# A change to a kernel

A Trainium2 kernel in raw Bass for eight cores. Each change is traced through the code before it is run; then its result is given, and at the end why.

## The inputs

From the reference program:

~~~python
kernel_name = 'mk_prb_d1_jaxref_2048_1448e3'
def setup_inputs(seed: int = 0):
    np.random.seed(seed)
    _w = jnp.asarray
    def _L0_attn_setup():
        import jax, jax.numpy as jnp
        import numpy as np
        B, T, D, S = (8, 4096, 2048, 64)
        key = jax.random.key(seed)
        ks = jax.random.split(key, 7)
        sd_in = 1.0 / np.sqrt(D)
        sd_s = 1.0 / np.sqrt(S)
        x = jax.random.normal(ks[0], (B, T, D), jnp.float32)
        Wa = jax.random.uniform(ks[1], (S, D), jnp.float32, -sd_in, sd_in)
        ba = jax.random.uniform(ks[2], (S,), jnp.float32, -sd_in, sd_in)
        Wb = jax.random.uniform(ks[3], (S, D), jnp.float32, -sd_in, sd_in)
        bb = jax.random.uniform(ks[4], (S,), jnp.float32, -sd_in, sd_in)
        Wout = jax.random.uniform(ks[5], (D, S), jnp.float32, -sd_s, sd_s)
        bout = jax.random.uniform(ks[6], (D,), jnp.float32, -sd_s, sd_s)
        return {'x': x, 'Wa': Wa, 'ba': ba, 'Wb': Wb, 'bb': bb, 'Wout': Wout, 'bout': bout}
    _L0_attn_in = _L0_attn_setup()
    def _L0_ffn_setup():
        import jax, jax.numpy as jnp
        import numpy as np
        B, S, D_IN, D_OUT = (4, 2048, 2048, 2048)
        EPS = 1e-10
        key = jax.random.key(seed)
        kx, kw, kb = jax.random.split(key, 3)
        x = jax.random.normal(kx, (B, S, D_IN), dtype=jnp.float32)
        weight = jax.random.normal(kw, (D_OUT, D_IN), dtype=jnp.float32) * 0.02
        bias = jax.random.normal(kb, (D_OUT,), dtype=jnp.float32) * 0.02
        return {'x': x, 'weight': weight, 'bias': bias}
    _L0_ffn_in = _L0_ffn_setup()
    _d = {
        "L0_attn_x": _L0_attn_in["x"],
        "L0_attn_Wa": _L0_attn_in["Wa"],
        "L0_attn_ba": _L0_attn_in["ba"],
        "L0_attn_Wb": _L0_attn_in["Wb"],
        "L0_attn_bb": _L0_attn_in["bb"],
        "L0_attn_Wout": _L0_attn_in["Wout"],
        "L0_attn_bout": _L0_attn_in["bout"],
        "L0_ffn_weight": _L0_ffn_in["weight"],
        "L0_ffn_bias": _L0_ffn_in["bias"],
    }
    _x0 = _d["L0_attn_x"]
    _d["L0_attn_x"] = jax.random.normal(jax.random.fold_in(jax.random.key(seed), 1), (8, 4096, 2048), dtype=_x0.dtype)
    del _x0
    return _d
~~~

## The kernel

This version passes the check below.

~~~python
import numpy as np
from contextlib import ExitStack
import concourse.bass as bass
import concourse.mybir as mybir
from concourse.bass_utils import run_bass_kernel_spmd
F32 = mybir.dt.float32
BF16 = mybir.dt.bfloat16
F16 = mybir.dt.float16
I32 = mybir.dt.int32
I16 = mybir.dt.int16
AF = mybir.ActivationFunctionType
OP = mybir.AluOpType
AX = mybir.AxisListType
T, D, S = 4096, 2048, 64
TT = 128
NT = T // TT
NCH = D // 128
NQ = 4
QW = D // NQ
NBANK = 6
NP = NT // 2
HD = D // 2
HC = NCH // 2
NSX = 6
MAGIC = 0x5F3759DF
INV_WN = 1.0 / (D * D)
EPS_W = 1e-10
EPS_LN = 1e-5
ABS_ACT = [c for c in range(NCH - 1) if c % 2 == 0]
ABS_DVE = [c for c in range(NCH - 1) if c % 2 == 1]
N_AA = len(ABS_ACT) + 2
N_AD = len(ABS_DVE) + 2
RND_DVE = [0, 4, 8, 12, 15]
RND_ACT = [c for c in range(NCH) if c not in RND_DVE]
PLAIN = ([(1, 2)] + [(0, q) for q in range(NQ)] + [(1, 0), (1, 1), (1, 3)]
         + [(2, q) for q in range(NQ)] + [(3, 2), (3, 3), (3, 0), (3, 1)])
NPL = len(PLAIN)
NFIRST = 7
PBANK = [6] + [i % NBANK for i in range(NPL - 1)]
SLOTS = [("X", "A11", "B11", None, 0, 0), ("Z", "A12", "B21", "ha0", 0, 0),
         ("X", "S2", "T2", None, 1, 0), ("Y", "S3", "T3", None, 1, 1),
         ("X", "S1", "T1", "hb1", 1, 1), ("Y", "A22", "T4", "hb0", 1, 0),
         ("X", "S4", "B22", "hd", 0, 1)]
NSL = 2 * len(SLOTS)
def unit_no(p, k):
    return NPL + NSL * (p - 2) + k + 1
def last_use(t):
    if t < 4:
        return 1 + max(i for i, (tt, _) in enumerate(PLAIN) if tt == t)
    return unit_no(t // 2, 3 if t % 2 == 0 else 11)
ORD = list(range(8)) + [t for n in range(4, NP) for t in (2 * n + 1, 2 * n)]
POS = {t: i for i, t in enumerate(ORD)}
TURNED = 6
def normed(t, half):
    return POS[t] + 1 if t < TURNED else TURNED + 2 * (POS[t] - TURNED) + half + 1
def build():
    nc = bass.Bass("TRN2", target_bir_lowering=False)
    x_d = nc.dram_tensor("x", [T, D], F32, kind="ExternalInput").ap()
    wt_d = nc.dram_tensor("wt", [D, D], F32, kind="ExternalInput").ap()
    wab_d = nc.dram_tensor("wab", [128, NCH * 128], F32, kind="ExternalInput").ap()
    bab_d = nc.dram_tensor("bab", [128, 1], F32, kind="ExternalInput").ap()
    wo_d = nc.dram_tensor("wo", [S, D], F32, kind="ExternalInput").ap()
    bo_d = nc.dram_tensor("bo", [1, D], F32, kind="ExternalInput").ap()
    bi_d = nc.dram_tensor("bi", [1, D], F32, kind="ExternalInput").ap()
    idn_d = nc.dram_tensor("idn", [128, 128], F16, kind="ExternalInput").ap()
    y_d = nc.dram_tensor("y", [T, D], F32, kind="ExternalOutput").ap()
    with ExitStack() as est:
        e = est.enter_context
        def sb(name, shape, dt):
            return e(nc.sbuf_tensor(name, shape, dt))
        def sem(name):
            return e(nc.semaphore(name))
        wbuf = sb("wbuf", [128, NCH * D], F32)
        wab = sb("wab_s", [128, NCH * 128], BF16)
        wocv = sb("wocv", [65, D], BF16)
        sx = sb("sx", [128, NSX * D], F32)
        xnT = sb("xnT", [128, 4 * D], F16)
        hA = sb("hA", [65, 4 * TT], BF16)
        hD = sb("hD", [128, 2 * TT], BF16)
        sa = sb("sa", [64, 2 * TT], F32)
        sb0 = sb("sb0", [64, 2 * TT], F32)
        hs = sb("hs", [64, 2 * TT], F32)
        h_in = sb("h_in", [64, 1], F32)
        bab = sb("bab_s", [128, 1], F32)
        sidn = sb("sidn", [128, 128], F16)
        ones = sb("ones", [128, 128], F32)
        acc = sb("acc", [128, N_AA + N_AD], F32)
        tot = sb("tot", [128, 1], F32)
        scl = sb("scl", [128, 1], F32)
        inv = sb("inv", [128, 1], F32)
        ninv = sb("ninv", [128, 1], F32)
        bst = sb("bst", [128, 2 * 24], F32)
        mv = sb("mv", [128, 4 * 2], F32)
        msq = sb("msq", [128, 2], F32)
        uu = sb("uu", [128, 2], F32)
        yr = sb("yr", [128, 4], F32)
        p1r = sb("p1r", [128, 4], F32)
        nmr = sb("nmr", [128, 4], F32)
        magic = sb("magic", [128, 2], I32)
        two_i = sb("two_i", [128, 2], I32)
        shi = sb("shi", [128, 2], I32)
        pu = e(nc.psum_tensor("pu", [128, NBANK * QW], F32))
        pt = e(nc.psum_tensor("pt", [128, QW], F32))
        pab = e(nc.psum_tensor("pab", [128, 512], F32))
        s_x = [sem(f"s_x{i}") for i in range(NSX)]
        s_st = [sem(f"s_st{i}") for i in range(NSX)]
        s_w = [sem(f"s_w{c}") for c in range(NCH)]
        s_wl = sem("s_wl")
        s_idn = sem("s_idn")
        s_bab = sem("s_bab")
        s_bo = sem("s_bo")
        s_bi = sem("s_bi")
        s_wabl = sem("s_wabl")
        s_wol = sem("s_wol")
        s_wo2 = sem("s_wo2")
        s_brow = sem("s_brow")
        s_ms = sem("s_ms")
        s_aa = sem("s_aa")
        s_ad = sem("s_ad")
        s_sum = sem("s_sum")
        s_inv = sem("s_inv")
        s_hrow = sem("s_hrow")
        s_rnd = sem("s_rnd")
        s_rnv = sem("s_rnv")
        s_tern = sem("s_tern")
        s_T = sem("s_T")
        s_S = sem("s_S")
        s_mv = sem("s_mv")
        s_stats = sem("s_stats")
        s_xnb = sem("s_xnb")
        s_tr = sem("s_tr")
        s_xnT = sem("s_xnT")
        s_dt = [sem(f"s_dt{h}") for h in range(2)]
        s_ab = sem("s_ab")
        s_tanh = sem("s_tanh")
        s_scan = sem("s_scan")
        s_hsb = sem("s_hsb")
        s_unit = sem("s_unit")
        s_ev = sem("s_ev")
        s_v = sem("s_v")
        block = e(nc.Block())
        ptr = pt[:, :].bitcast(F16)
        def wslot(c):
            return wbuf[:, c * D:(c + 1) * D]
        wh = wbuf[:, :].bitcast(F16)
        def wpart(c, lo, hi):
            return wh[:, 2 * D * c + lo:2 * D * c + hi]
        def wpair(c, lo, hi):
            return wh[:, 2 * D * c:2 * D * (c + 2)].rearrange(
                "p (c w) -> p c w", c=2)[:, :, lo:hi]
        wint = xnT[:, 3 * D:4 * D].bitcast(I16)
        wo2 = wpart(5, HD, D).bitcast(BF16)
        xnb = wpair(6, HD, D)
        def xs(t, lo=0, hi=D):
            return sx[:, (t % NSX) * D + lo:(t % NSX) * D + hi]
        def xT(t, lo=0, hi=D):
            return xnT[:, (t % 4) * D + lo:(t % 4) * D + hi]
        def bank(b):
            if b == NBANK:
                return pt[:, :]
            return pu[:, b * QW:(b + 1) * QW]
        def sfac(n, i):
            c = {1: 0, 2: 1, 3: 2, 4: 3 + n % 2}[i]
            return wpart(c, HD, D)
        def left(p, name, c):
            if name == "A11":
                return xT(2 * p, 128 * c, 128 * (c + 1))
            if name == "A12":
                return xT(2 * p, HD + 128 * c, HD + 128 * (c + 1))
            if name == "A22":
                return xT(2 * p + 1, HD + 128 * c, HD + 128 * (c + 1))
            return sfac(p, int(name[1]))[:, 128 * c:128 * (c + 1)]
        def right(name, c, h):
            slot, lo = {"B11": (0, 0), "B21": (HC, 0), "B22": (HC, HD),
                        "T1": (0, D), "T2": (0, D + HD),
                        "T3": (HC, D), "T4": (HC, D + HD)}[name]
            return wpart(slot + c, lo + h * QW, lo + (h + 1) * QW)
        def slot_bank(p, k):
            x0, z0 = (0, 4) if p % 2 == 0 else (4, 0)
            return {"X": x0, "Y": 2, "Z": z0}[SLOTS[k // 2][0]] + k % 2
        def target(p, k):
            _, _, _, _, tile, half = SLOTS[k // 2]
            return 2 * p + tile, half * HD + (k % 2) * QW
        @block.sync
        def _(sync):
            def load(t):
                if t >= NSX:
                    sync.wait_ge(s_st[t % NSX], 32 * (t // NSX))
                sync.dma_start(out=xs(t), in_=x_d[TT * t:TT * (t + 1), :]
                               ).then_inc(s_x[t % NSX], 16)
            def store(t, lo, hi, evicted, inc=16):
                sync.wait_ge(s_ev, evicted)
                sync.dma_start(out=y_d[TT * t:TT * (t + 1), lo:hi], in_=xs(t, lo, hi)
                               ).then_inc(s_st[t % NSX], 16)
            def turn(t):
                sync.wait_ge(s_unit, last_use(t - 4))
                for half in range(2):
                    sync.wait_ge(s_xnb, normed(t, half))
                    sync.dma_start_transpose(
                        out=xT(t, half * HD, (half + 1) * HD).rearrange(
                            "p (c w) -> p c w", c=HC),
                        in_=xnb[:, half, :]).then_inc(s_dt[half], 16)
            load(0)
            load(1)
            for c in range(NCH - 1):
                sync.dma_start(out=wslot(c),
                               in_=wt_d[128 * c:128 * (c + 1), :]
                               ).then_inc(s_w[c], 16)
            c = NCH - 1
            sync.dma_start(out=wbuf[:, c * D:c * D + HD],
                           in_=wt_d[128 * c:128 * (c + 1), 0:HD]).then_inc(s_w[c], 16)
            sync.dma_start(out=wbuf[:, c * D + HD:(c + 1) * D],
                           in_=wt_d[128 * c:128 * (c + 1), HD:D]).then_inc(s_wl, 16)
            load(2)
            load(3)
            sync.wait_ge(s_brow, 1)
            load(4)
            load(5)
            for t in range(4):
                store(t, 0, HD, last_use(t))
                store(t, HD, D, last_use(t))
                if t == 1:
                    load(6)
                    load(7)
                if t == 2:
                    turn(6)
            turn(7)
            for p in range(2, NP):
                m = p + 2
                a, b = 2 * p, 2 * p + 1
                if m < NP:
                    load(2 * m + 1)
                    load(2 * m)
                store(a, 0, HD, unit_no(p, 3))
                store(b, HD, D, unit_no(p, 9))
                if m < NP:
                    turn(2 * m + 1)
                store(b, 0, HD, unit_no(p, 11))
                if m < NP:
                    turn(2 * m)
                if p + 1 < NP:
                    store(a, HD, D, unit_no(p, 13))
                else:
                    store(a, HD, HD + QW, unit_no(p, 12))
                    store(a, HD + QW, D, unit_no(p, 13))
            for i in range(NSX):
                tiles = len(range(i, NT, NSX))
                more = 16 if i == (NT - 2) % NSX else 0
                sync.wait_ge(s_st[i], 32 * tiles + more)
        @block.scalar
        def _(scalar):
            scalar.dma_start(out=sidn[:, :], in_=idn_d[:, :]).then_inc(s_idn, 16)
            scalar.dma_start(out=bab[:, :], in_=bab_d[:, :]).then_inc(s_bab, 16)
            scalar.dma_start(out=xs(4)[64:65, :], in_=bo_d[:, :]).then_inc(s_bo, 16)
            scalar.dma_start(out=xs(5)[64:65, :], in_=bi_d[:, :]).then_inc(s_bi, 16)
            def norm(t):
                scalar.wait_ge(s_stats, POS[t] + 1 if t >= TURNED or t in (2, 3) else
                               t // 2 * 2 + 2)
                if t == 3:
                    scalar.wait_ge(s_tern, NCH + 1)
                elif 4 <= t < TURNED:
                    scalar.wait_ge(s_unit, last_use(t - 4))
                i = t % 4
                if t < TURNED:
                    scalar.activation(xT(t), xs(t), AF.Identity, bias=nmr[:, i:i + 1],
                                      scale=yr[:, i:i + 1]).then_inc(s_xnb, 1)
                    return
                if POS[t] == TURNED:
                    scalar.wait_ge(s_T, 8)
                    scalar.wait_ge(s_unit, 14)
                for half in range(2):
                    if POS[t] > TURNED:
                        scalar.wait_ge(s_dt[half], 16 * (POS[t] - TURNED))
                    scalar.activation(xnb[:, half, :], xs(t, half * HD, (half + 1) * HD),
                                      AF.Identity, bias=nmr[:, i:i + 1],
                                      scale=yr[:, i:i + 1]).then_inc(s_xnb, 1)
            def resid(t):
                scalar.wait_ge(s_xnb, normed(t, 1))
                i = t % 4
                scalar.activation(xs(t), xs(t), AF.Identity, bias=nmr[:, i:i + 1],
                                  scale=p1r[:, i:i + 1]).then_inc(s_v, 1)
            def evict_T(t, half):
                scalar.wait_ge(s_tr, 2 * POS[t] + half + 1)
                scalar.copy(xT(t, half * HD, (half + 1) * HD), ptr
                            ).then_inc(s_xnT, 1)
            def gates(n):
                scalar.wait_ge(s_ab, n + 1)
                if n >= 1:
                    scalar.wait_ge(s_scan, n)
                scalar.activation(sa[:, :], pab[0:64, 0:2 * TT], AF.Tanh,
                                  bias=bab[0:64, :])
                scalar.activation(sb0[:, :], pab[64:128, 0:2 * TT], AF.Tanh,
                                  bias=bab[64:128, :]).then_inc(s_tanh, 1)
            def states(n):
                scalar.wait_ge(s_scan, n + 1)
                if n >= 2:
                    scalar.wait_ge(s_unit, 8 * (n - 1) if n < 4 else
                                   unit_no(n - 2, NSL - 1))
                i = n % 2
                if n >= 2:
                    scalar.activation(hD[0:64, i * TT:(i + 1) * TT], hs[:, 0:TT],
                                      AF.Identity, bias=0.0, scale=inv[0:64, :])
                    scalar.activation(hD[64:128, i * TT:(i + 1) * TT], hs[:, TT:2 * TT],
                                      AF.Identity, bias=0.0, scale=ninv[0:64, :])
                scalar.activation(hA[0:64, 2 * i * TT:2 * (i + 1) * TT], hs[:, :],
                                  AF.Identity, bias=0.0, scale=inv[0:64, :]
                                  ).then_inc(s_hsb, 1)
            def absum(c, i, lo, hi):
                scalar.wait_ge(s_w[c], 16)
                if hi > HD and lo > 0:
                    scalar.wait_ge(s_wl, 16)
                if i >= 1:
                    scalar.wait_ge(s_aa, i)
                scalar.activation(pu[:, 0:hi - lo],
                                  wbuf[:, c * D + lo:c * D + hi], AF.Abs,
                                  accum_out=acc[:, i:i + 1]).then_inc(s_aa, 1)
            absum(0, 0, 0, D)
            norm(0)
            norm(1)
            absum(2, 1, 0, D)
            evict_T(0, 0)
            evict_T(0, 1)
            evict_T(1, 0)
            evict_T(1, 1)
            for i, c in enumerate(ABS_ACT):
                if i >= 2:
                    absum(c, i, 0, D)
                if i == 3:
                    resid(0)
                    resid(1)
            absum(NCH - 1, N_AA - 2, 0, QW)
            absum(NCH - 1, N_AA - 1, HD, HD + QW)
            scalar.wait_ge(s_inv, 1)
            scalar.wait_ge(s_bab, 16)
            for i, c in enumerate(RND_ACT):
                scalar.activation(wslot(c).bitcast(I16)[:, 0:D], wslot(c), AF.Identity,
                                  bias=0.0, scale=inv[:, :]).then_inc(s_rnd, 1)
                if i == 7:
                    gates(0)
            states(0)
            for n in range(1, NP):
                a, b = 2 * n, 2 * n + 1
                if n < TURNED // 2:
                    norm(a)
                    evict_T(a, 0)
                    norm(b)
                    evict_T(a, 1)
                    resid(a)
                    evict_T(b, 0)
                    evict_T(b, 1)
                    if n == 2:
                        norm(6)
                    resid(b)
                elif n > 3:
                    norm(a)
                    resid(a)
                gates(n)
                if n == 2:
                    norm(7)
                states(n)
                if n == 2:
                    resid(6)
                    resid(7)
                elif 3 <= n < NP - 1:
                    norm(b + 2)
                    resid(b + 2)
        @block.vector
        def _(vector):
            vector.memset(ones[:, :], 1.0)
            vector.memset(h_in[:, :], 0.0).then_inc(s_ms, 1)
            def stats(t):
                vector.wait_ge(s_x[t % NSX], 16 * (t // NSX + 1))
                lo = (t % 2) * 24
                for q in range(4):
                    vector.bn_stats(bst[:, lo + 6 * q:lo + 6 * q + 6],
                                    xs(t, 512 * q, 512 * (q + 1)))
                vector.drain()
                i = 2 * (t % 4)
                vector.bn_aggr(mv[:, i:i + 2], bst[:, lo:lo + 24]).then_inc(s_mv, 1)
            def scan(n):
                vector.wait_ge(s_tanh, n + 1)
                if n >= 1:
                    vector.wait_ge(s_hsb, n)
                vector.tensor_tensor_scan(hs[:, :], sa[:, :], sb0[:, :], h_in[:, 0:1],
                                          OP.mult, OP.add).then_inc(s_scan, 1)
                vector.drain()
                vector.tensor_copy(h_in[:, 0:1], hs[:, 2 * TT - 1:2 * TT])
            def add_to(out, b):
                vector.scalar_tensor_tensor(out, bank(b), scl[:, :], out,
                                            OP.mult, OP.add).then_inc(s_ev, 1)
            def plain(u):
                t, q = PLAIN[u]
                vector.wait_ge(s_v, POS[t] + 1)
                vector.wait_ge(s_unit, u + 1)
                add_to(xs(t, q * QW, (q + 1) * QW), PBANK[u])
            def take(p, k):
                t, lo = target(p, k)
                vector.wait_ge(s_v, POS[t] + 1)
                before = [j for j in range(k) if target(p, j) == (t, lo)]
                if before:
                    vector.wait_ge(s_ev, unit_no(p, before[-1]))
                vector.wait_ge(s_unit, unit_no(p, k))
                add_to(xs(t, lo, lo + QW), slot_bank(p, k))
            def absum(c, i, lo, hi):
                vector.wait_ge(s_w[c], 16)
                if hi > HD and lo > QW:
                    vector.wait_ge(s_wl, 16)
                vector.tensor_reduce(acc[:, N_AA + i:N_AA + i + 1],
                                     wbuf[:, c * D + lo:c * D + hi], axis=AX.X,
                                     op=OP.add, apply_absolute_value=True
                                     ).then_inc(s_ad, 1)
            def ternary(c):
                of = wint if c in RND_DVE else wslot(c).bitcast(I16)[:, 0:D]
                if c in RND_DVE:
                    vector.wait_ge(s_rnv, RND_DVE.index(c) + 2)
                else:
                    vector.wait_ge(s_rnd, RND_ACT.index(c) + 1)
                vector.tensor_scalar(wpart(c, 0, D), of, -1.0, 1.0,
                                     OP.max, OP.min).then_inc(s_tern, 1)
            def rounded(c):
                vector.wait_ge(s_tern, RND_DVE[RND_DVE.index(c) - 1] + 2)
                vector.tensor_scalar(wint, wslot(c), inv[:, :], None,
                                     OP.mult).then_inc(s_rnv, 1)
            def t1(c):
                vector.tensor_tensor(wpair(c, D, D + HD), wpair(c, HD, D),
                                     wpair(c, 0, HD), OP.subtract).then_inc(s_T, 1)
            def t3(c):
                vector.tensor_tensor(wpair(HC + c, D, D + HD), wpair(HC + c, HD, D),
                                     wpair(c, HD, D), OP.subtract).then_inc(s_T, 1)
            def t2(c):
                vector.tensor_tensor(wpair(c, D + HD, 2 * D), wpair(HC + c, D, D + HD),
                                     wpair(c, 0, HD), OP.add).then_inc(s_T, 1)
            def t4(c):
                vector.tensor_tensor(wpair(HC + c, D + HD, 2 * D), wpair(HC + c, 0, HD),
                                     wpair(c, D + HD, 2 * D), OP.subtract
                                     ).then_inc(s_T, 1)
            def s13(n):
                a, b = 2 * n, 2 * n + 1
                if n < TURNED // 2:
                    vector.wait_ge(s_xnT, 4 * n + 4)
                else:
                    for half in range(2):
                        vector.wait_ge(s_dt[half], 16 * (2 * n + 2 - TURNED))
                vector.tensor_tensor(sfac(n, 1), xT(b, 0, HD), xT(b, HD, D), OP.add
                                     ).then_inc(s_S, 1)
                vector.tensor_tensor(sfac(n, 3), xT(a, 0, HD), xT(b, 0, HD), OP.subtract
                                     ).then_inc(s_S, 1)
            def s2(n):
                vector.wait_ge(s_S, 4 * (n - 2) + 2)
                vector.tensor_tensor(sfac(n, 2), sfac(n, 1), xT(2 * n, 0, HD),
                                     OP.subtract).then_inc(s_S, 1)
            def s4(n):
                vector.wait_ge(s_S, 4 * (n - 2) + 3)
                vector.tensor_tensor(sfac(n, 4), xT(2 * n, HD, D), sfac(n, 2),
                                     OP.subtract).then_inc(s_S, 1)
            stats(0)
            stats(1)
            vector.wait_ge(s_bo, 16)
            vector.wait_ge(s_bi, 16)
            vector.tensor_tensor(wocv[64:65, :], xs(4)[64:65, :], xs(5)[64:65, :],
                                 OP.add).then_inc(s_brow, 1)
            for i, c in enumerate(ABS_DVE):
                absum(c, i, 0, D)
            absum(NCH - 1, N_AD - 2, QW, HD)
            absum(NCH - 1, N_AD - 1, HD + QW, D)
            vector.wait_ge(s_sum, 1)
            vector.reduce_sum(tot[:, :], pab[:, 256:256 + N_AA + N_AD], axis=AX.X)
            vector.drain()
            vector.tensor_scalar(scl[:, :], tot[:, :], INV_WN, EPS_W, OP.mult, OP.add)
            vector.drain()
            vector.reciprocal(inv[:, :], scl[:, :]).then_inc(s_inv, 1)
            vector.drain()
            for i, lo in enumerate((0, HD)):
                vector.tensor_scalar(wint[:, lo:lo + HD], wslot(0)[:, lo:lo + HD],
                                     inv[:, :], None, OP.mult).then_inc(s_rnv, 1)
                vector.wait_ge(s_rnv, i + 1)
                vector.tensor_scalar(wpart(0, lo, lo + HD), wint[:, lo:lo + HD],
                                     -1.0, 1.0, OP.max, OP.min).then_inc(s_tern, 1)
            for c in range(NCH):
                if c > 0:
                    ternary(c)
                if c == 5:
                    stats(2)
                elif c == 8:
                    stats(3)
                elif c == 13:
                    scan(0)
                elif c == 9:
                    vector.tensor_scalar(ninv[:, :], inv[:, :], -1.0, None, OP.mult
                                         ).then_inc(s_inv, 1)
                if c + 2 in RND_DVE:
                    rounded(c + 2)
            stats(4)
            stats(5)
            for u in range(NFIRST):
                plain(u)
            plain(7)
            for c in range(0, HC, 2):
                t1(c)
            scan(1)
            t3(0)
            t3(2)
            plain(8)
            plain(9)
            stats(ORD[6])
            t3(4)
            t3(6)
            plain(10)
            stats(ORD[7])
            plain(11)
            vector.wait_ge(s_T, 8)
            t2(0)
            t2(2)
            plain(12)
            plain(13)
            t2(4)
            t2(6)
            plain(14)
            s13(2)
            s2(2)
            s4(2)
            plain(15)
            scan(2)
            for p in range(2, NP):
                n, m = p + 1, p + 2
                take(p, 0)
                take(p, 1)
                if p == 2:
                    vector.wait_ge(s_T, 12)
                    t4(0)
                    t4(2)
                take(p, 2)
                take(p, 3)
                if p == 2:
                    t4(4)
                    t4(6)
                take(p, 4)
                take(p, 5)
                if m < NP:
                    stats(2 * m + 1)
                take(p, 6)
                take(p, 7)
                if m < NP:
                    stats(2 * m)
                take(p, 8)
                if n < NP:
                    scan(n)
                take(p, 9)
                if n < NP:
                    s13(n)
                take(p, 10)
                if n < NP:
                    s2(n)
                take(p, 11)
                if n < NP:
                    s4(n)
                take(p, 12)
                take(p, 13)
        @block.tensor
        def _(tensor):
            used = {}
            def turn(t, half):
                if half == 0:
                    tensor.wait_ge(s_xnb, POS[t] + 1)
                if POS[t] > 0 or half > 0:
                    tensor.wait_ge(s_xnT, 2 * POS[t] + half)
                if t == 2 and half == 0:
                    tensor.wait_ge(s_ev, 1)
                for c in range(8):
                    lo = half * HD + 128 * c
                    ins = tensor.transpose(ptr[:, 128 * c:128 * (c + 1)],
                                           xT(t, lo, lo + 128), sidn[:, :])
                ins.then_inc(s_tr, 1)
            def gate(n):
                if n < TURNED // 2:
                    tensor.wait_ge(s_xnT, 4 * n + 4)
                else:
                    for half in range(2):
                        tensor.wait_ge(s_dt[half], 16 * (2 * n + 2 - TURNED))
                if n >= 1:
                    tensor.wait_ge(s_tanh, n)
                two = xnT[:, (2 * n % 4) * D:(2 * n % 4 + 2) * D].rearrange(
                    "p (t w) -> p t w", t=2)
                for c in range(NCH):
                    ins = tensor.matmul(pab[:, 0:2 * TT], wab[:, 128 * c:128 * (c + 1)],
                                        two[:, :, 128 * c:128 * (c + 1)],
                                        start=(c == 0), stop=(c == NCH - 1))
                ins.then_inc(s_ab, 1)
            def plain_part(u, lo, hi):
                t, q = PLAIN[u]
                b = PBANK[u]
                if lo == 0:
                    if b in used:
                        tensor.wait_ge(s_ev, used[b])
                    used[b] = u + 1
                for c in range(lo, hi):
                    tensor.matmul(bank(b), xT(t, 128 * c, 128 * (c + 1)),
                                  wpart(c, q * QW, (q + 1) * QW), start=(c == 0),
                                  stop=False)
            def plain_mix(u):
                t, q = PLAIN[u]
                tensor.wait_ge(s_hsb, t // 2 + 1)
                tensor.matmul(bank(PBANK[u]), hA[:, (t % 4) * TT:(t % 4 + 1) * TT],
                              wocv[:, q * QW:(q + 1) * QW], start=False, stop=True
                              ).then_inc(s_unit, 1)
            def plain(u):
                plain_part(u, 0, NCH)
                plain_mix(u)
            def slot(p, k):
                _, lname, rname, state, _, _ = SLOTS[k // 2]
                b = slot_bank(p, k)
                h = k % 2
                tensor.wait_ge(s_ev, used[b])
                used[b] = unit_no(p, k)
                if p == 2 and rname[0] == "T":
                    tensor.wait_ge(s_T, {"1": 4, "3": 8, "2": 12, "4": 16}[rname[1]])
                if lname[0] == "S":
                    tensor.wait_ge(s_S, 4 * (p - 2) + {"1": 1, "3": 2, "2": 3, "4": 4
                                                       }[lname[1]])
                fresh = lname in ("A11", "A12", "S3")
                for c in range(HC):
                    ins = tensor.matmul(bank(b), left(p, lname, c), right(rname, c, h),
                                        start=(fresh and c == 0),
                                        stop=(state is None and c == HC - 1),
                                        skip_group_check=not fresh)
                i = p % 2
                if state is not None:
                    tensor.wait_ge(s_hsb, p + 1)
                if state == "ha0":
                    ins = tensor.matmul(bank(b), hA[:, 2 * i * TT:(2 * i + 1) * TT],
                                        wocv[:, h * QW:(h + 1) * QW],
                                        start=False, stop=True,
                                        skip_group_check=not fresh)
                elif state == "hb0":
                    ins = tensor.matmul(bank(b), hA[:, (2 * i + 1) * TT:2 * (i + 1) * TT],
                                        wocv[:, h * QW:(h + 1) * QW],
                                        start=False, stop=True,
                                        skip_group_check=not fresh)
                elif state == "hb1":
                    ins = tensor.matmul(bank(b), hA[:, (2 * i + 1) * TT:2 * (i + 1) * TT],
                                        wocv[:, HD + h * QW:HD + (h + 1) * QW],
                                        start=False, stop=True,
                                        skip_group_check=not fresh)
                elif state == "hd":
                    if p == 2:
                        tensor.wait_ge(s_wo2, 32)
                    ins = tensor.matmul(bank(b), hD[:, i * TT:(i + 1) * TT],
                                        wo2[:, h * QW:(h + 1) * QW],
                                        start=False, stop=True,
                                        skip_group_check=not fresh)
                ins.then_inc(s_unit, 1)
            tensor.wait_ge(s_idn, 16)
            turn(0, 0)
            turn(0, 1)
            turn(1, 0)
            turn(1, 1)
            def busy(n):
                for _ in range(n):
                    tensor.matmul(bank(5), xnT[:, 0:128], xnT[:, 0:QW], start=True,
                                  stop=True)
            tensor.wait_ge(s_ms, 1)
            tensor.wait_ge(s_xnT, 4)
            tensor.wait_ge(s_w[NCH - 2], 16)
            busy(5)
            tensor.wait_ge(s_w[NCH - 1], 16)
            busy(4)
            tensor.wait_ge(s_wl, 16)
            busy(2)
            tensor.wait_ge(s_aa, N_AA)
            tensor.wait_ge(s_ad, N_AD)
            tensor.matmul(pab[:, 256:256 + N_AA + N_AD], ones[:, :], acc[:, :],
                          start=True, stop=True).then_inc(s_sum, 1)
            busy(6)
            for c in range(NCH):
                if c == 0:
                    tensor.wait_ge(s_tern, 1)
                    for u in (1, 2, 5, 6):
                        plain_part(u, 0, 1)
                    tensor.wait_ge(s_tern, 2)
                    for u in (3, 4, 0):
                        plain_part(u, 0, 1)
                else:
                    tensor.wait_ge(s_tern, c + 2)
                    for u in range(NFIRST):
                        plain_part(u, c, c + 1)
                if c == 6:
                    tensor.wait_ge(s_wabl, 16)
                    gate(0)
            tensor.wait_ge(s_brow, 1)
            tensor.wait_ge(s_hrow, 1)
            tensor.wait_ge(s_wol, 16)
            for u in range(NFIRST):
                plain_mix(u)
            turn(2, 0)
            plain_part(7, 0, HC)
            turn(2, 1)
            plain_part(7, HC, NCH)
            plain_mix(7)
            turn(3, 0)
            plain_part(8, 0, HC)
            turn(3, 1)
            plain_part(8, HC, NCH)
            gate(1)
            plain_part(9, 0, NCH)
            plain_mix(8)
            plain_mix(9)
            plain(10)
            turn(4, 0)
            plain(11)
            turn(4, 1)
            plain(12)
            turn(5, 0)
            plain(13)
            turn(5, 1)
            plain(14)
            gate(2)
            plain(15)
            for p in range(2, NP):
                n = p + 1
                for k in range(NSL):
                    slot(p, k)
                    if n < NP and k == 6:
                        gate(n)
        @block.gpsimd
        def _(g):
            g.memset(magic[:, :], MAGIC)
            g.memset(two_i[:, :], 2)
            def chain(first, last):
                k = last - first + 1
                i = first % 4
                both = mv[:, 2 * i:2 * (i + k)].rearrange("p (t s) -> p s t", s=2)
                r = yr[:, i:i + k]
                u, m, h = uu[:, 0:k], msq[:, 0:k], shi[:, 0:k]
                g.wait_ge(s_mv, POS[last] + 1)
                if last >= 4:
                    g.wait_ge(s_xnb, normed(last - 4, 1))
                    g.wait_ge(s_v, POS[last - 4] + 1)
                g.drain()
                g.tensor_scalar(u, both[:, 1, :], EPS_LN, None, OP.add)
                g.drain()
                g.tensor_tensor(h, u.bitcast(I32), two_i[:, 0:k], OP.divide)
                g.drain()
                g.tensor_tensor(r.bitcast(I32), magic[:, 0:k], h, OP.subtract)
                g.tensor_scalar(u, u, -0.5, None, OP.mult)
                cols = [slice(c, c + 1) for c in range(k)]
                for _i in range(3):
                    g.drain()
                    for c in cols:
                        g.tensor_scalar(m[:, c], r[:, c], r[:, c], u[:, c],
                                        OP.mult, OP.mult)
                    g.drain()
                    for c in cols:
                        g.tensor_scalar(r[:, c], m[:, c], 1.5, r[:, c],
                                        OP.add, OP.mult)
                g.drain()
                for c in cols:
                    g.tensor_scalar(nmr[:, i + c.start:i + c.stop], both[:, 0, c], -1.0,
                                    r[:, c], OP.mult, OP.mult)
                g.tensor_scalar(p1r[:, i:i + k], r, 1.0, None, OP.add)
                g.drain().then_inc(s_stats, k)
            chain(0, 1)
            g.wait_ge(s_wl, 16)
            g.dma_start(out=wab[:, :], in_=wab_d[:, :]).then_inc(s_wabl, 16)
            g.dma_start(out=wocv[0:64, :], in_=wo_d[:, :]).then_inc(s_wol, 16)
            g.wait_ge(s_inv, 1)
            for i in range(4):
                g.tensor_scalar(hA[64:65, i * TT:(i + 1) * TT], ones[64:65, :],
                                inv[64:65, :], None, OP.mult)
            g.drain().then_inc(s_hrow, 1)
            chain(2, 2)
            chain(3, 3)
            chain(4, 5)
            for t in ORD[TURNED:TURNED + 2]:
                chain(t, t)
            g.wait_ge(s_unit, 14)
            g.wait_ge(s_T, 8)
            g.dma_start(out=wo2[0:64, :], in_=wo_d[:, HD:D]).then_inc(s_wo2, 16)
            g.dma_start(out=wo2[64:128, :], in_=wo_d[:, HD:D]).then_inc(s_wo2, 16)
            for t in ORD[TURNED + 2:]:
                chain(t, t)
    return nc
_CACHE = {}
def kernel(L0_attn_x, L0_attn_Wa, L0_attn_ba, L0_attn_Wb, L0_attn_bb,
           L0_attn_Wout, L0_attn_bout, L0_ffn_weight, L0_ffn_bias):
    f32 = np.float32
    x = np.ascontiguousarray(np.asarray(L0_attn_x, dtype=f32))
    wab = np.concatenate([np.asarray(L0_attn_Wa, dtype=f32),
                          np.asarray(L0_attn_Wb, dtype=f32)], axis=0)
    wab = np.ascontiguousarray(wab.reshape(128, NCH, 128).transpose(2, 1, 0)
                               ).reshape(128, NCH * 128)
    bab = np.concatenate([np.asarray(L0_attn_ba, dtype=f32),
                          np.asarray(L0_attn_bb, dtype=f32)]).reshape(128, 1)
    wo = np.ascontiguousarray(np.asarray(L0_attn_Wout, dtype=f32).T)
    bo = np.asarray(L0_attn_bout, dtype=f32).reshape(1, D)
    wt = np.ascontiguousarray(np.asarray(L0_ffn_weight, dtype=f32).T)
    bi = np.asarray(L0_ffn_bias, dtype=f32).reshape(1, D)
    if "nc" not in _CACHE:
        _CACHE["nc"] = build()
    nc = _CACHE["nc"]
    idn = np.eye(128, dtype=f32).astype(np.float16)
    shared = dict(wab=wab, bab=bab, wo=wo, bo=bo, bi=bi, wt=wt, idn=idn)
    in_maps = [dict(shared, x=np.ascontiguousarray(x[b])) for b in range(8)]
    res = run_bass_kernel_spmd(nc, in_maps, core_ids=list(range(8)))
    out = np.stack([np.asarray(res.results[b]["y"]) for b in range(8)], axis=0)
    return out.astype(np.float32, copy=False)
~~~

## The check

Each version is built for the chip and then run in the instruction-level simulator with its race detector on. The run must end, and the outputs must be finite and agree with the reference within bounds. A version can fail by a data race, a semaphore race, a deadlock, NaN or inf, wrong values, a read of memory that it has not written, or a refusal by the build. The simulator fills memory that was never written with NaN and refuses most reads of bytes that still belong to an earlier tile. The race detector takes semaphore waits and drains, with what follows from them, as order. Queue order serves between TensorE's matmuls and transposes, except in the row-tile case below; on another engine it does not order a compute instruction's write after an earlier compute instruction's read, whatever the distance. It also counts as data races, when nothing orders them, two engines on one PSUM bank and 32-partition quadrant, reads included; two matmuls from different row tiles of one tiling mode into one bank and quadrant; and two Pool instructions in which different Q7 cores both read or both write the same 16 partitions, the cores being counted from each operand's start partition. A wait on an engine's compute instruction covers its earlier compute instructions. Most reads of SBUF or PSUM bytes last written under another tensor's name are refused, padding included.

## Change 1, to the kernel above

~~~diff
--- before.py
+++ after.py
@@ -32,6 +32,8 @@
 N_AD = len(ABS_DVE) + 2
 RND_DVE = [0, 4, 8, 12, 15]
 RND_ACT = [c for c in range(NCH) if c not in RND_DVE]
+PIECES = [(0, QW), (QW, HD), (HD, D)]
+NPC = len(PIECES)
 PLAIN = ([(1, 2)] + [(0, q) for q in range(NQ)] + [(1, 0), (1, 1), (1, 3)]
          + [(2, q) for q in range(NQ)] + [(3, 2), (3, 3), (3, 0), (3, 1)])
 NPL = len(PLAIN)
@@ -84,8 +86,7 @@
         bab = sb("bab_s", [128, 1], F32)
         sidn = sb("sidn", [128, 128], F16)
         ones = sb("ones", [128, 128], F32)
-        acc = sb("acc", [128, N_AA + N_AD], F32)
-        tot = sb("tot", [128, 1], F32)
+        acc = sb("acc", [128, N_AA + N_AD + 1], F32)
         scl = sb("scl", [128, 1], F32)
         inv = sb("inv", [128, 1], F32)
         ninv = sb("ninv", [128, 1], F32)
@@ -178,6 +179,8 @@
         def slot_bank(p, k):
             x0, z0 = (0, 4) if p % 2 == 0 else (4, 0)
             return {"X": x0, "Y": 2, "Z": z0}[SLOTS[k // 2][0]] + k % 2
+        def tail(p, k):
+            return p == NP - 1 and k == NSL - 1
         def target(p, k):
             _, _, _, _, tile, half = SLOTS[k // 2]
             return 2 * p + tile, half * HD + (k % 2) * QW
@@ -242,10 +245,11 @@
                     store(a, HD, D, unit_no(p, 13))
                 else:
                     store(a, HD, HD + QW, unit_no(p, 12))
-                    store(a, HD + QW, D, unit_no(p, 13))
+                    store(a, HD + QW, HD + QW + QW // 2, unit_no(p, 13))
+                    store(a, HD + QW + QW // 2, D, unit_no(p, 13) + 1)
             for i in range(NSX):
                 tiles = len(range(i, NT, NSX))
-                more = 16 if i == (NT - 2) % NSX else 0
+                more = 32 if i == (NT - 2) % NSX else 0
                 sync.wait_ge(s_st[i], 32 * tiles + more)
         @block.scalar
         def _(scalar):
@@ -257,7 +261,7 @@
                 scalar.wait_ge(s_stats, POS[t] + 1 if t >= TURNED or t in (2, 3) else
                                t // 2 * 2 + 2)
                 if t == 3:
-                    scalar.wait_ge(s_tern, NCH + 1)
+                    scalar.wait_ge(s_tern, NCH + NPC - 1)
                 elif 4 <= t < TURNED:
                     scalar.wait_ge(s_unit, last_use(t - 4))
                 i = t % 4
@@ -345,8 +349,8 @@
                     evict_T(a, 0)
                     norm(b)
                     evict_T(a, 1)
+                    evict_T(b, 0)
                     resid(a)
-                    evict_T(b, 0)
                     evict_T(b, 1)
                     if n == 2:
                         norm(6)
@@ -366,7 +370,8 @@
                     resid(b + 2)
         @block.vector
         def _(vector):
-            vector.memset(ones[:, :], 1.0)
+            vector.memset(ones[:, :], INV_WN)
+            vector.memset(acc[:, N_AA + N_AD:], EPS_W / INV_WN / 128)
             vector.memset(h_in[:, :], 0.0).then_inc(s_ms, 1)
             def stats(t):
                 vector.wait_ge(s_x[t % NSX], 16 * (t // NSX + 1))
@@ -399,8 +404,17 @@
                 before = [j for j in range(k) if target(p, j) == (t, lo)]
                 if before:
                     vector.wait_ge(s_ev, unit_no(p, before[-1]))
+                b = slot_bank(p, k)
+                if tail(p, k):
+                    for i in range(2):
+                        vector.wait_ge(s_unit, unit_no(p, k) + i)
+                        out = xs(t, lo + i * QW // 2, lo + (i + 1) * QW // 2)
+                        vector.scalar_tensor_tensor(
+                            out, bank(b)[:, i * QW // 2:(i + 1) * QW // 2], scl[:, :],
+                            out, OP.mult, OP.add).then_inc(s_ev, 1)
+                    return
                 vector.wait_ge(s_unit, unit_no(p, k))
-                add_to(xs(t, lo, lo + QW), slot_bank(p, k))
+                add_to(xs(t, lo, lo + QW), b)
             def absum(c, i, lo, hi):
                 vector.wait_ge(s_w[c], 16)
                 if hi > HD and lo > QW:
@@ -412,13 +426,13 @@
             def ternary(c):
                 of = wint if c in RND_DVE else wslot(c).bitcast(I16)[:, 0:D]
                 if c in RND_DVE:
-                    vector.wait_ge(s_rnv, RND_DVE.index(c) + 2)
+                    vector.wait_ge(s_rnv, RND_DVE.index(c) + NPC)
                 else:
                     vector.wait_ge(s_rnd, RND_ACT.index(c) + 1)
                 vector.tensor_scalar(wpart(c, 0, D), of, -1.0, 1.0,
                                      OP.max, OP.min).then_inc(s_tern, 1)
             def rounded(c):
-                vector.wait_ge(s_tern, RND_DVE[RND_DVE.index(c) - 1] + 2)
+                vector.wait_ge(s_tern, RND_DVE[RND_DVE.index(c) - 1] + NPC)
                 vector.tensor_scalar(wint, wslot(c), inv[:, :], None,
                                      OP.mult).then_inc(s_rnv, 1)
             def t1(c):
@@ -464,17 +478,15 @@
             absum(NCH - 1, N_AD - 2, QW, HD)
             absum(NCH - 1, N_AD - 1, HD + QW, D)
             vector.wait_ge(s_sum, 1)
-            vector.reduce_sum(tot[:, :], pab[:, 256:256 + N_AA + N_AD], axis=AX.X)
-            vector.drain()
-            vector.tensor_scalar(scl[:, :], tot[:, :], INV_WN, EPS_W, OP.mult, OP.add)
+            vector.reduce_sum(scl[:, :], pab[:, 256:256 + N_AA + N_AD + 1], axis=AX.X)
             vector.drain()
             vector.reciprocal(inv[:, :], scl[:, :]).then_inc(s_inv, 1)
             vector.drain()
-            for i, lo in enumerate((0, HD)):
-                vector.tensor_scalar(wint[:, lo:lo + HD], wslot(0)[:, lo:lo + HD],
+            for i, (lo, hi) in enumerate(PIECES):
+                vector.tensor_scalar(wint[:, lo:hi], wslot(0)[:, lo:hi],
                                      inv[:, :], None, OP.mult).then_inc(s_rnv, 1)
                 vector.wait_ge(s_rnv, i + 1)
-                vector.tensor_scalar(wpart(0, lo, lo + HD), wint[:, lo:lo + HD],
+                vector.tensor_scalar(wpart(0, lo, hi), wint[:, lo:hi],
                                      -1.0, 1.0, OP.max, OP.min).then_inc(s_tern, 1)
             for c in range(NCH):
                 if c > 0:
@@ -491,8 +503,10 @@
                 if c + 2 in RND_DVE:
                     rounded(c + 2)
             stats(4)
+            for u in range(3):
+                plain(u)
             stats(5)
-            for u in range(NFIRST):
+            for u in range(3, NFIRST):
                 plain(u)
             plain(7)
             for c in range(0, HC, 2):
@@ -618,12 +632,24 @@
                     tensor.wait_ge(s_S, 4 * (p - 2) + {"1": 1, "3": 2, "2": 3, "4": 4
                                                        }[lname[1]])
                 fresh = lname in ("A11", "A12", "S3")
+                i = p % 2
+                if tail(p, k):
+                    for lo in (0, QW // 2):
+                        hi = lo + QW // 2
+                        for c in range(HC):
+                            tensor.matmul(bank(b)[:, lo:hi], left(p, lname, c),
+                                          right(rname, c, h)[:, lo:hi], start=False,
+                                          stop=False, skip_group_check=True)
+                        tensor.matmul(bank(b)[:, lo:hi], hD[:, i * TT:(i + 1) * TT],
+                                      wo2[:, h * QW + lo:h * QW + hi], start=False,
+                                      stop=True, skip_group_check=True
+                                      ).then_inc(s_unit, 1)
+                    return
                 for c in range(HC):
                     ins = tensor.matmul(bank(b), left(p, lname, c), right(rname, c, h),
                                         start=(fresh and c == 0),
                                         stop=(state is None and c == HC - 1),
                                         skip_group_check=not fresh)
-                i = p % 2
                 if state is not None:
                     tensor.wait_ge(s_hsb, p + 1)
                 if state == "ha0":
@@ -668,28 +694,33 @@
             busy(2)
             tensor.wait_ge(s_aa, N_AA)
             tensor.wait_ge(s_ad, N_AD)
-            tensor.matmul(pab[:, 256:256 + N_AA + N_AD], ones[:, :], acc[:, :],
+            tensor.matmul(pab[:, 256:256 + N_AA + N_AD + 1], ones[:, :], acc[:, :],
                           start=True, stop=True).then_inc(s_sum, 1)
             busy(6)
             for c in range(NCH):
                 if c == 0:
                     tensor.wait_ge(s_tern, 1)
-                    for u in (1, 2, 5, 6):
+                    for u in (1, 5):
                         plain_part(u, 0, 1)
                     tensor.wait_ge(s_tern, 2)
+                    for u in (2, 6):
+                        plain_part(u, 0, 1)
+                    tensor.wait_ge(s_tern, 3)
                     for u in (3, 4, 0):
                         plain_part(u, 0, 1)
                 else:
-                    tensor.wait_ge(s_tern, c + 2)
+                    tensor.wait_ge(s_tern, c + NPC)
                     for u in range(NFIRST):
                         plain_part(u, c, c + 1)
+                        if c == NCH - 1 and u == 0:
+                            tensor.wait_ge(s_brow, 1)
+                            tensor.wait_ge(s_hrow, 1)
+                            tensor.wait_ge(s_wol, 16)
+                            plain_mix(0)
                 if c == 6:
                     tensor.wait_ge(s_wabl, 16)
                     gate(0)
-            tensor.wait_ge(s_brow, 1)
-            tensor.wait_ge(s_hrow, 1)
-            tensor.wait_ge(s_wol, 16)
-            for u in range(NFIRST):
+            for u in range(1, NFIRST):
                 plain_mix(u)
             turn(2, 0)
             plain_part(7, 0, HC)
@@ -765,7 +796,7 @@
             g.wait_ge(s_inv, 1)
             for i in range(4):
                 g.tensor_scalar(hA[64:65, i * TT:(i + 1) * TT], ones[64:65, :],
-                                inv[64:65, :], None, OP.mult)
+                                inv[64:65, :], 1.0 / INV_WN, OP.mult, OP.mult)
             g.drain().then_inc(s_hrow, 1)
             chain(2, 2)
             chain(3, 3)
~~~

### Trace

Step 1. The diff in order.
- `PIECES`, `NPC = 3`: constants replacing the two halves of weight chunk 0.
- `acc` gains one column, `tot` goes.
- `tail(p, k)` marks p = 15, k = 13.
- Sync: the last store of tile 30 becomes two; `more` goes from 16 to 32 on `s_st[0]`.
- Scalar: `norm(3)` waits `s_tern` at `NCH + NPC - 1`; `evict_T(b, 0)` moves before `resid(a)`.
- Vector: `ones` holds `INV_WN`, a constant goes into the new `acc` column, `scl` is reduced directly; `take` splits at the tail; `s_rnv`/`s_tern` offsets become NPC; chunk 0 runs in three pieces; `plain(0..2)` precede `stats(5)`.
- Tensor: the tail slot runs in two column halves with two `s_unit` increments; the sum matmul is one column wider; chunk 0 is gated in three; `plain_mix(0)` comes earlier.
- Pool: `hA` row 64 gains a factor `1.0 / INV_WN`.

Step 2. Scale arithmetic. N_AA = 8 + 2 = 10 and N_AD = 7 + 2 = 9, so `acc` is 20 wide and the matmul writes `pab[:, 256:276]`, inside one bank. The extra column sums to 128 * INV_WN * EPS_W / INV_WN / 128 = EPS_W, and the others to the mean. Who writes the column before TensorE reads it? The memset precedes `vector.memset(h_in[:, :], 0.0).then_inc(s_ms, 1)`, and TensorE does `tensor.wait_ge(s_ms, 1)`. The value is right and ordered. `scl` is written, then drained, then read by `reciprocal`; the removed drain guarded only `tot` and the dropped instruction.

Step 3. The `ones` row in `hA`: INV_WN = 2^-22, so ones * inv * 2^22 gives inv exactly. A pointer scalar plus an immediate is the form `chain` also uses on Pool. Pool waits `s_inv`, which follows the memset on VectorE. Only the sum matmul and this row read `ones`.

Step 4. Chunk 0 in place. Piece 1 reads f32 elements 0..512 and, after `s_rnv` 1, writes fp16 bytes 0..2^10, over f32 elements 0..256. Piece 2 reads 512..1024 and writes over 256..512, already read. Piece 3 reads 1024..2048 and writes over 512..1024, read by piece 2. Each write follows `vector.wait_ge(s_rnv, i + 1)`. No unread byte is lost.

Step 5. Counts. `s_rnv` is 3 after chunk 0; `rounded(4)` makes 4, and `ternary(4)` waits 1 + 3 = 4. `rounded(4)` waits `s_tern` 0 + 3 = 3; `rounded(8)` waits 4 + 3 = 7, which is the count after `ternary(4)`; `rounded(15)` waits 12 + 3 = 15. The total is 3 + 15 = 18, equal to `norm(3)`'s 16 + 3 - 1. TensorE for chunk c waits c + 3: 4 at c = 1, 18 at c = 15. At c = 0, units 1 and 5 are quarter 0, units 2 and 6 quarter 1, units 3, 4, 0 quarters 2, 3, 2, matching the pieces. The counts agree.

Step 6. The early `plain_mix(0)`: it needs `s_hsb` 1, `s_brow`, `s_hrow`, `s_wol`. `states(0)` follows `scan(0)` at VectorE's c = 13, which needs `gates(0)` after TensorE's `gate(0)` at c = 6. None of these needs TensorE beyond c = 15, unit 0. VectorE then reads `pt`, while TensorE writes banks 0 to 5. `turn(2, 0)` waits `s_ev` 1 before writing `pt`. Safe.

Step 7. Does `plain(0..2)` before `stats(5)` close a cycle? They need `s_v` 2 at most, from `resid(0)` and `resid(1)`, and `s_unit` 3, from mixes needing `s_hsb` 1. Neither depends on `norm(4)`, which is what `stats(5)` feeds. No cycle.

Step 8. `evict_T(b, 0)` before `resid(a)`. For n = 1 it waits `s_tr` 7, from `turn(3, 0)`. Before that TensorE runs unit 7, on bank 0, with `s_ev` 2; `plain(0)` and `plain(1)` need `s_v` 2 at most. `resid(2)` feeds `plain(8)`, `s_ev` 9, which is not needed here. For n = 2, `turn(5, 0)` follows units 10 to 12, whose `s_ev` waits are 5, 6, 7; `s_v` for tile 4 is first needed by `take(2, ...)`. No deadlock, and `s_xnT` increments keep their order.

Step 9. The tail's counts. p = 15 is odd, so x0 = 4 and `slot_bank(15, 13)` = 5. TensorE increments `s_unit` to unit_no(15, 13) and then to that plus 1. VectorE waits the same two values and increments `s_ev` twice; the stores wait unit_no(15, 13) and one more. Tile 30 gets four stores, 64 = 32 + 32 above the count of its earlier tiles, as `more = 32` says. The skipped `s_hsb` wait was met at earlier slots of p = 15 on the same engine. Both halves use `start=False`, so no bits are cleared, and accumulation onto S1's contents continues.

Step 10. The tail's bank. What keeps VectorE's read of the first half apart from TensorE's writes of the second? QW = 512 fp32 is 2 KiB, so `bank(b)[:, 0:256]` and `bank(b)[:, 256:512]` are one bank, on all four quadrants. TensorE's code is `for lo in (0, QW // 2):` with eight matmuls, one state matmul with `.then_inc(s_unit, 1)`, and straight into lo = 256; no wait on `s_ev` stands between the halves. The only `s_ev` wait, `tensor.wait_ge(s_ev, used[b])`, is before both.
VectorE does `vector.wait_ge(s_unit, unit_no(p, k) + i)`; at i = 0 this passes once the first half is done, then `scalar_tensor_tensor` reads `bank(b)[:, 0:256]`. The nine matmuls of the second half are ordered neither before nor after this read. The Trainium skill's PSUM page says that a TensorE write and a VectorE read on one bank and quadrant collide even at disjoint columns, and that guarding must be by bank and quadrant. The check counts this as a data race.

Step 11. Could another wait order them? The second half reads `hD`, `wo2`, `sfac(15, 4)` and the `B22` weights, all ready before the slot began, and VectorE's i = 0 wait does not reach the second increment. Nothing orders the pair, and the intended overlap is this very access.

Step 12. Everything before p = 15, k = 13 traces clean, so the tail is met first: an unordered PSUM bank conflict in bank 5 between the second half's matmuls and the first half's eviction. The values would otherwise be right, and no deadlock or unwritten read was found. The forecast is a data race.

Verdict before the run: it fails with a data race (chance of passing: 4 in 100).

### Result

The version failed with a data race.

~~~text
PsumBankConflict: PSUM bank conflict (core 0): DVE READ(pu) and the earlier PE WRITE(pu) both use PSUM bank 5, partitions 0-31, and nothing orders them: the earlier instruction is PE instruction #2331 and engine DVE is only synchronized with PE instructions through #2322.
Prior Instruction I-4921 :  PE Matmult out=[dt.float32@pu_set+2816:[[3072, 128], [1, 256]]] in=[dt.bfloat16@wbuf_set+22272:[[65536, 128], [1, 256]], dt.bfloat16@hD_set+128:[[256, 128], [1, 128]]] start_tensor_calc=False stop_tensor_calc=True tile_size=(128, 128) tile_position=(0, 0)  update:S[s_unit]++1
Current Instruction I-2040 : DVE TensorScalarPtr out=[dt.float32@sx_set+1536:[[12288, 128], [1, 256]]] in=[dt.float32@pu_set+2560:[[3072, 128], [1, 256]], dt.float32@scl_set:[[1, 128], [1, 1]], dt.float32@sx_set+1536:[[12288, 128], [1, 256]]] op0=AluOpType.mult reverse0=False op1=AluOpType.add reverse1=False apply_transpose=False is_tensor_scalar_addr=False is_scalar_tensor_tensor=True is_tensor_tensor_scan=False negate_second_output=False  update:S[s_ev]++1
~~~

## Trying a fix

Step 10 found it: PE #2331, I-4921, writes `pu` from column 2816 while DVE's I-2040 reads from 2560, both in bank 5, and DVE is synchronized only through #2322, nine matmuls earlier. The second half needs another bank, its bank 5 partial sum being evicted separately.

~~~diff
--- before.py
+++ after.py
@@ -407,10 +407,12 @@
                 b = slot_bank(p, k)
                 if tail(p, k):
-                    for i in range(2):
-                        vector.wait_ge(s_unit, unit_no(p, k) + i)
-                        out = xs(t, lo + i * QW // 2, lo + (i + 1) * QW // 2)
-                        vector.scalar_tensor_tensor(
-                            out, bank(b)[:, i * QW // 2:(i + 1) * QW // 2], scl[:, :],
-                            out, OP.mult, OP.add).then_inc(s_ev, 1)
+                    vector.wait_ge(s_unit, unit_no(p, k))
+                    add_to(xs(t, lo, lo + QW), b)
+                    vector.wait_ge(s_unit, unit_no(p, k) + 1)
+                    vector.wait_ge(s_ev, unit_no(p, k))
+                    out = xs(t, lo + QW // 2, lo + QW)
+                    vector.scalar_tensor_tensor(
+                        out, bank(slot_bank(p, 2))[:, 0:QW // 2], scl[:, :],
+                        out, OP.mult, OP.add).then_inc(s_ev, 1)
                     return
                 vector.wait_ge(s_unit, unit_no(p, k))
@@ -637,11 +639,13 @@
                     for lo in (0, QW // 2):
                         hi = lo + QW // 2
+                        dst = bank(b if lo == 0 else slot_bank(p, 2))[:, 0:QW // 2]
                         for c in range(HC):
-                            tensor.matmul(bank(b)[:, lo:hi], left(p, lname, c),
-                                          right(rname, c, h)[:, lo:hi], start=False,
-                                          stop=False, skip_group_check=True)
-                        tensor.matmul(bank(b)[:, lo:hi], hD[:, i * TT:(i + 1) * TT],
+                            tensor.matmul(dst, left(p, lname, c),
+                                          right(rname, c, h)[:, lo:hi],
+                                          start=(lo > 0 and c == 0),
+                                          stop=False, skip_group_check=(lo == 0))
+                        tensor.matmul(dst, hD[:, i * TT:(i + 1) * TT],
                                       wo2[:, h * QW + lo:h * QW + hi], start=False,
-                                      stop=True, skip_group_check=True
+                                      stop=True, skip_group_check=(lo == 0)
                                       ).then_inc(s_unit, 1)
                     return
~~~

The second half writes bank 0, whose eviction at k = 2 is covered by the slot's `s_ev` wait for unit 9 of p = 15. DVE meanwhile adds all of bank 5, including the upper columns' sum through S1. The new risk is the second update of those `sx` columns, ordered by the added `s_ev` wait. Increment counts and stores stay unchanged; a fault hidden in the other reordered parts is the remaining doubt. Chance of passing: 91 in 100.

The patched version passed the check.

The pass confirms that no PSUM conflict remains and that the separate sum through bank 5 and bank 0 gives right values; the patched version was not run on a chip. It cures the fault: the second half's nine matmuls no longer touch the bank being read, so that overlap stays. Given up is the half-width first eviction: it now covers 512 columns before the first store. Bank 1, evicted after k = 3, would serve too. Another bank was not strictly needed: a TensorE wait for `s_ev` at unit_no(15, 13) before the second half would also order the pair, but it would take away the overlap.

## Why change 1 failed

The deciding rule comes from the Trainium skill's PSUM page: engines must be kept apart by bank and quadrant, not by column. The passing kernel incremented `s_unit` only after a slot's last matmul, and the bank's next use waited on `s_ev`.

A chip would be harmed where the accesses overlap: the page gives `PSUM_COLLISION`, status 1004 and wrong read data even for disjoint columns (not run).

The trace in hindsight. Steps 10 and 11 hold and decided it. Recounting the semaphore totals (18 for `s_tern`, 3, 7 and 15 for the waits of `rounded(4)`, `rounded(8)` and `rounded(15)`, 64 on tile 30), the banks and the 20-column sum gives the same numbers. The failing run got as far as the tail. The patched version keeps the other hunks and passes, which settles steps 2 to 8 for the check, though no run tested those hunks one by one. It also keeps step 9's counts, while the second half no longer continues on S1's contents: it starts fresh, and VectorE adds that partial sum separately. No second fault was named.

To carry over. When a unit's matmuls are split so that eviction can begin early, check that the part being read and the part still being written lie in different PSUM banks or quadrants, or that a wait orders the two accesses. Different columns of one bank do not separate them.
